# A change to a kernel

A Trainium2 kernel in Tile for eight cores. Each change is traced through the code before it is run; then its result is given, and at the end why.

## The inputs

From the reference program:

~~~python
kernel_name = 'mk_vit_tower_d1_tok_img768_r4_f9647e'
~~~

The reference program's inputs, by name, type and shape, before any split over the cores:

~~~text
x: bfloat16 [16, 3, 96, 96]
L0_tok_conv_w: bfloat16 [192, 3, 16, 16]
L0_tok_conv_b: bfloat16 [192]
L0_tok_pos_table: bfloat16 [1024, 192]
L0_attn_norm1_w: bfloat16 [192]
L0_attn_in_proj_W: bfloat16 [192, 1025]
L0_attn_conv_w: bfloat16 [640, 4]
L0_attn_conv_b: bfloat16 [640]
L0_attn_dt_bias: bfloat16 [1]
L0_attn_A_log: bfloat16 [1]
L0_attn_D: bfloat16 [1]
L0_attn_ssm_norm_w: bfloat16 [384]
L0_attn_out_proj_W: bfloat16 [384, 192]
L0_attn_norm2_w: bfloat16 [192]
L0_attn_mlp_W1: bfloat16 [192, 768]
L0_attn_mlp_W2: bfloat16 [768, 192]
L0_ffn_Wg: bfloat16 [192, 8]
L0_ffn_W1: bfloat16 [8, 192, 384]
L0_ffn_b1: bfloat16 [8, 384]
L0_ffn_W2: bfloat16 [8, 384, 192]
L0_ffn_b2: bfloat16 [8, 192]
~~~

## The kernel

This version passes the check below.

~~~python
import numpy as np
import concourse.bass as bass
from concourse import mybir
BF = mybir.dt.bfloat16
F32 = mybir.dt.float32
AF = mybir.ActivationFunctionType
OP = mybir.AluOpType
ET = mybir.EngineType
U = 76
G1 = 40
EPS = 1e-5
def input_shard_spec():
    return {"x": (("core_a", "core_b", "hbm"), None, None, None)}
def _consts():
    repa = np.zeros((128, U), np.float32)
    repb = np.zeros((128, U), np.float32)
    eq = np.zeros((128, U), np.float32)
    for im in range(2):
        o = im * G1
        for a in range(36):
            ph, pw = a // 6, a % 6
            (repb if pw >= 3 else repa)[(36 if ph >= 3 else 0) + a, o + a] = 1.0
            repa[72, o + a] = 1.0
            eq[o + a, o + a] = 1.0
    return np.concatenate([repa, repb, eq], axis=1)
def kernel(tc, ins, outs):
    nc = tc.nc
    V, S, P, PE, Y = nc.vector, nc.scalar, nc.gpsimd, nc.tensor, nc.sync
    import ml_dtypes
    cst_d = nc.inline_tensor(_consts().astype(ml_dtypes.bfloat16), name="cst_tab")
    NC = 3 * U
    with tc.sbuf_pool(name="sb", bufs=1) as sb, tc.psum_pool(name="ps", bufs=1) as ps, \
            tc.manual_schedule(engines={ET.PE, ET.Activation, ET.SP, ET.DVE, ET.Pool}):
        def st(shape, dt=BF, name=None):
            return sb.tile(shape, dt, name=name)
        def pt(shape, tag, dt=F32):
            return ps.tile(shape, dt, name=tag, tag=tag)
        def im2(ap):
            return ap.rearrange("p ... (b l) -> p ... b l", b=2)
        S.preload_act_table_set("softplus")
        cst = st([128, NC], name="cst")
        xs = st([112, 16 * U], name="xs")
        cw = st([96, 2, 768], name="cw")
        posb = st([73, 384], name="posb")
        wi = st([96, 2, 1025], name="wi")
        wd = st([96, 2], name="wd")
        cwk = st([128, 5, 4], name="cwk")
        cb = st([1, 640], name="cb")
        sc = st([U, 3], name="sc")
        n1 = st([96, 2], name="n1")
        n2 = st([96, 2], name="n2")
        nw = st([128, 3], name="nw")
        wo = st([128, 3, 192], name="wo")
        w1 = st([96, 2, 768], name="w1")
        w2 = st([128, 6, 192], name="w2")
        wg = st([96, 2, 8], name="wg")
        ew1 = st([97, 8, 2, 384], name="ew1")
        ew2 = st([128, 8, 3, 192], name="ew2")
        eb2 = st([8, 192], name="eb2")
        z0 = st([128, 512], name="z0")
        ones = st([128, 128], name="ones")
        V.memset(z0[:], 0.0)
        V.memset(ones[:], 1.0)
        V.memset(xs[0:32, 576:16 * G1], 0.0)
        V.memset(xs[32:64, :], 0.0)
        x = ins["x"]
        cwd = ins["L0_tok_conv_w"][:, :, :, :].rearrange("(a p) c i j -> p a (c i j)", p=96)
        pos = ins["L0_tok_pos_table"][:, :]
        def loadx(q, c, b):
            q.dma_start(out=xs[c * 16:(c + 1) * 16, b * 16 * G1:b * 16 * G1 + 576].rearrange("p (h w) -> p h w", h=6),
                        in_=x[b, c, :, :].rearrange("(ph i) w -> i ph w", i=16))
        Y.dma_start(out=cw[:, 0, :], in_=cwd[:, 0, :])
        Y.dma_start(out=cw[:, 1, :], in_=cwd[:, 1, :])
        for c in (1, 2):
            for b in range(2):
                loadx(Y, c, b)
        Y.dma_start(out=posb[72:73, 0:192], in_=ins["L0_tok_conv_b"][:].unsqueeze(0))
        Y.dma_start(out=cst[:], in_=cst_d[:, :])
        Y.dma_start(out=wd[:], in_=ins["L0_attn_in_proj_W"][:, 1024:1025].rearrange("(p c) n -> p (c n)", c=2))
        Y.dma_start(out=n1[:], in_=ins["L0_attn_norm1_w"][:].rearrange("(p c) -> p c", c=2))
        Y.dma_start(out=sc[:, 0:1], in_=ins["L0_attn_A_log"][:].unsqueeze(0).to_broadcast([U, 1]))
        Y.dma_start(out=sc[:, 2:3], in_=ins["L0_attn_dt_bias"][:].unsqueeze(0).to_broadcast([U, 1]))
        Y.dma_start(out=wi[:], in_=ins["L0_attn_in_proj_W"][:, :].rearrange("(p c) n -> p c n", c=2))
        Y.dma_start(out=cb[:], in_=ins["L0_attn_conv_b"][:].unsqueeze(0))
        Y.dma_start(out=sc[:, 1:2], in_=ins["L0_attn_D"][:].unsqueeze(0).to_broadcast([U, 1]))
        Y.dma_start(out=wo[:], in_=ins["L0_attn_out_proj_W"][:, :].rearrange("(c p) n -> p c n", c=3))
        Y.dma_start(out=nw[:], in_=ins["L0_attn_ssm_norm_w"][:].rearrange("(c p) -> p c", c=3))
        Y.dma_start(out=n2[:], in_=ins["L0_attn_norm2_w"][:].rearrange("(p c) -> p c", c=2))
        Y.dma_start(out=w1[:], in_=ins["L0_attn_mlp_W1"][:, :].rearrange("(p c) n -> p c n", c=2))
        Y.dma_start(out=w2[:], in_=ins["L0_attn_mlp_W2"][:, :].rearrange("(p c) n -> p c n", c=6))
        Y.dma_start(out=wg[:], in_=ins["L0_ffn_Wg"][:, :].rearrange("(p c) n -> p c n", c=2))
        Y.dma_start(out=eb2[:], in_=ins["L0_ffn_b2"][:, :])
        Y.dma_start(out=ew1[96:97, :, 0, :], in_=ins["L0_ffn_b1"][:, :].unsqueeze(0))
        for h in range(2):
            es = slice(4 * h, 4 * h + 4)
            Y.dma_start(out=ew1[0:96, es, :, :], in_=ins["L0_ffn_W1"][es, :, :].rearrange("e (p c) n -> p e c n", c=2))
        for h in range(2):
            es = slice(4 * h, 4 * h + 4)
            Y.dma_start(out=ew2[:, es, :, :], in_=ins["L0_ffn_W2"][es, :, :].rearrange("e (p c) n -> p e c n", c=3))
        loadx(P, 0, 0)
        loadx(P, 0, 1)
        ident = st([128, 128], name="ident")
        P.affine_select(ident[:], ones[:], [[-1, 128]], OP.is_equal, 0.0, base=0, channel_multiplier=1)
        idU = ident[0:U, 0:U]
        P.dma_start(out=cwk[:], in_=ins["L0_attn_conv_w"][:, :].rearrange("(q p) k -> p q k", p=128))
        for o in range(2):
            P.dma_start(out=posb[36 * o:36 * o + 36, :],
                        in_=bass.AP(pos.tensor, o * 32 * 192, [[160 * 192, 6], [5 * 192, 6], [1, 384]]))
        repA = cst[0:73, 0:U]
        repB = cst[0:72, U:2 * U]
        eq = cst[0:U, 2 * U:3 * U]
        bW = pt([128, 512], "bW")
        def warm(n, cols=128):
            for _ in range(n):
                PE.matmul(bW[:, 0:cols], z0[:, 0:128], z0[:, 0:cols], start=True, stop=True, skip_group_check=True)
        mh = st([U, 1], F32, name="mh")
        V.memset(mh[:], -0.5)
        ee = st([U, 1], F32, name="ee")
        V.memset(ee[:], float(np.e))
        onf = st([U, U], F32, name="onf")
        V.memset(onf[:], 1.0)
        xr = st([128, 5, U + 3], name="xr")
        V.memset(xr[:, :, 0:3], 0.0)
        hg = st([128, 8, 3, U], name="hg")
        V.memset(hg[:, :, :, 36:G1], 0.0)
        xF = st([97, 2, U], name="xF")
        V.memset(xF[96:97, :, :], 1.0)
        def pow_rs(a, name):
            r = st([U, 1], F32, name=name)
            P.tensor_tensor(r[:], a, mh[:], OP.pow)
            return r
        def rstd(v, name, scale=1.0, add=EPS):
            a = st([U, 1], F32, name=name + "a")
            V.tensor_scalar(a[:], v, scale, add, OP.mult, OP.add)
            return pow_rs(a[:], name)
        dg = st([128, 5, 4, 128], name="dg")
        cwf = st([128, 5, 4], F32, name="cwf")
        def mkdg(eng, q, ks=range(4)):
            for k in ks:
                if eng is S:
                    S.activation(dg[:, q, k, :], ident[:], AF.Copy, scale=cwf[:, q, k:k + 1])
                else:
                    V.tensor_scalar(dg[:, q, k, :], ident[:], cwk[:, q, k:k + 1], None, OP.mult)
        pws = [pt([128, 8, 96], f"b{h}", BF) for h in range(3)]
        for h in range(3):
            PE.matmul(pws[h][:].rearrange("p j o -> p (j o)").bitcast(F32), z0[:, 0:128], z0[:, 0:384], start=True, stop=True)
        warm(2, 512)
        warm(1)
        wT = st([112, 8, 192], name="wT")
        for a in range(2):
            for j in range(8):
                for u in range(2):
                    bank = pws[0] if a == 0 else pws[1 + j // 4]
                    PE.transpose(bank[u * 64:u * 64 + 48, j, :], cw[:, a, u * 8 + j:768:16], ident[0:96, 0:96])
        warm(5)
        V.tensor_copy(wT[:, :, 0:96], pws[0][0:112, :, :])
        V.tensor_copy(xs[64:112, 0:16 * U - 8], xs[0:48, 8:16 * U])
        V.tensor_copy(cwf[:], cwk[:])
        mkdg(V, 3)
        mkdg(V, 4)
        mkdg(V, 1, range(2))
        S.copy(wT[:, 0:4, 96:192], pws[1][0:112, 0:4, :])
        S.copy(wT[:, 4:8, 96:192], pws[2][0:112, 4:8, :])
        mkdg(S, 0)
        scf = st([U, 3], F32, name="scf")
        wdn = st([96, 2], F32, name="wdn")
        P.tensor_tensor(wdn[:], wd[:], n1[:], OP.mult)
        P.tensor_copy(scf[:, 0:1], sc[:, 0:1])
        aexp = st([U, 1], F32, name="aexp")
        P.tensor_tensor(aexp[:], ee[:], scf[:, 0:1], OP.pow)
        dwd = st([96, 2, 96], name="dwd")
        pwB = pt([U, 2, 96], "b3")
        wB = st([U, 192], name="wB")
        H = pt([U, 192], "bH")
        for i, j in enumerate((0, 1, 2, 3, 4, 5, 6, 7)):
            PE.matmul(H[:], xs[:, j:16 * U:16], wT[:, j, :], start=(i == 0), stop=False)
        PE.matmul(H[:], repB, posb[0:72, 192:384], start=False, stop=False)
        PE.matmul(H[:], repA, posb[0:73, 0:192], start=False, stop=True)
        for c in range(2):
            S.activation(dwd[:, c, :], ident[0:96, 0:96], AF.Copy, scale=wdn[:, c:c + 1])
        warm(6)
        for c in range(2):
            PE.matmul(pwB[:, c, :], ones[0:96, 0:U], dwd[:, c, :], start=True, stop=True)
        mkdg(S, 1, range(2, 3))
        S.copy(wB[:].rearrange("t (p c) -> t c p", c=2), pwB[:])
        mkdg(S, 1, range(3, 4))
        mkdg(S, 2, range(1))
        warm(14)
        st1 = st([U, 6], F32, name="st1")
        mv1 = st([U, 2], F32, name="mv1")
        V.bn_stats(st1[:], H[:])
        V.bn_aggr(mv1[:], st1[:])
        r2 = rstd(mv1[:, 1:2], "r2", 1.0 + EPS, EPS * EPS)
        d2 = st([U, U], name="d2")
        P.tensor_scalar(d2[:], idU, r2[:, 0:1], 1.0, OP.mult, OP.mult)
        hc = st([U, 192], name="hc")
        V.tensor_scalar(hc[:], H[:], mv1[:, 0:1], None, OP.subtract)
        junk0 = st([U, 192], name="junk0")
        sdt = st([U, 1], F32, name="sdt")
        V.scalar_tensor_tensor(junk0[:], H[:], mv1[:, 0:1], wB[:], OP.subtract, OP.mult, accum_out=sdt[:])
        V.tensor_copy(scf[:, 2:3], sc[:, 2:3])
        pT = pt([96, 2, U], "b0")
        hcv = hc[:].rearrange("t (p c) -> t c p", c=2)
        for c in range(2):
            PE.matmul(pT[:, c, :], hcv[:, c, :], idU, start=True, stop=True)
        hF = st([96, 2, U], name="hF")
        warm(6)
        V.tensor_tensor(hF[:], pT[:], n1[:].unsqueeze(2).to_broadcast([96, 2, U]), OP.mult)
        dtc = st([U, 1], F32, name="dtc")
        S.activation(dtc[:], sdt[:], AF.Softplus, scale=r2[:, 0:1], bias=scf[:, 2:3])
        S.preload_act_table_set("silu_and_others")
        pr = pt([128, 5, U], "b2")
        pR2 = pt([128, U], "b1")
        PE.matmul(pR2[:], ones[0:U, 0:128], d2[:], start=True, stop=True)
        for q in (3, 4):
            for c in range(2):
                PE.matmul(pr[:, q, :], wi[:, c, 384 + q * 128:512 + q * 128], hF[:, c, :], start=(c == 0), stop=(c == 1))
        for q in (0, 1, 2):
            for c in range(2):
                PE.matmul(pr[:, q, :], wi[:, c, 384 + q * 128:512 + q * 128], hF[:, c, :], start=(c == 0), stop=(c == 1))
        pBC = pt([128, 2, U], "b4")
        for q in range(2):
            PE.matmul(pBC[:, q, :], cb[0:1, 384 + q * 128:512 + q * 128], ones[0:1, 0:U], start=(q == 0), stop=False, skip_group_check=True)
        pX = pt([U, 384], "b5")
        PE.matmul(pX[:], ones[0:1, 0:U], cb[0:1, 0:384], start=True, stop=False, skip_group_check=True)
        r2B = st([128, U], F32, name="r2B")
        V.tensor_copy(r2B[:], pR2[:])
        for k in (1, 2):
            P.tensor_scalar(dg[:, 2, k, :], ident[:], cwf[:, 2, k:k + 1], 1.0, OP.mult, OP.mult)
        eA = st([U, 1], F32, name="eA")
        av = st([U, 1], F32, name="av")
        V.tensor_scalar(eA[:], dtc[:], aexp[:, 0:1], -1.0, OP.mult, OP.mult)
        P.tensor_tensor(av[:], ee[:], eA[:], OP.pow)
        def rb(n):
            return r2B[:].unsqueeze(1).to_broadcast([128, n, U])
        V.tensor_tensor(xr[:, 3:5, 3:], pr[:, 3:5, :], rb(2), OP.mult)
        V.tensor_tensor(xr[:, 0:3, 3:], pr[:, 0:3, :], rb(3), OP.mult)
        mkdg(V, 2, range(3, 4))
        pz = pt([128, 3, U], "b3")
        for c3 in range(2):
            for c in range(2):
                PE.matmul(pz[:, c3, :], wi[:, c, c3 * 128:c3 * 128 + 128], hF[:, c, :], start=(c == 0), stop=(c == 1))
        for q in range(2):
            for k in range(4):
                PE.matmul(pBC[:, q, :], dg[:, 3 + q, k, :], xr[:, 3 + q, k:k + U], start=False, stop=(q == 1 and k == 3), skip_group_check=True)
        for c in range(2):
            PE.matmul(pz[:, 2, :], wi[:, c, 256:384], hF[:, c, :], start=(c == 0), stop=(c == 1))
        dav = st([U, U], F32, name="dav")
        V.tensor_scalar(dav[:], eq, av[:, 0:1], None, OP.mult)
        ddt = st([U, U], F32, name="ddt")
        V.tensor_scalar(ddt[:], eq, dtc[:, 0:1], None, OP.mult)
        P.tensor_copy(scf[:, 1:2], sc[:, 1:2])
        dI = st([U, U], name="dI")
        P.tensor_scalar(dI[:], eq, scf[:, 1:2], 1.0, OP.mult, OP.mult)
        sB = st([128, 2, U], name="sB")
        S.activation(sB[:], pBC[:], AF.Silu)
        paB = pt([U, U], "b0")
        for q in range(3):
            if q == 2:
                PE.matmul(paB[:], onf[:], dav[:], start=True, stop=True)
            for k in range(4):
                PE.matmul(pX[:, q * 128:(q + 1) * 128], xr[:, q, k:k + U], dg[:, q, k, :], start=False, stop=(k == 3), skip_group_check=True)
        zt = st([128, 3, U], name="zt")
        V.tensor_tensor(zt[:], pz[:], rb(3), OP.mult)
        Q = st([U, U], F32, name="Q")
        V.tensor_tensor_scan(Q[:], paB[:], ddt[:], 0.0, OP.mult, OP.add)
        pG = pt([U, U], "b4")
        PE.matmul(pG[:], sB[:, 0, :], sB[:, 1, :], start=True, stop=True)
        M = st([U, U], name="M")
        V.tensor_tensor(M[:], pG[:], Q[:], OP.mult)
        py = pt([128, 3, U], "b2")
        sX = st([U, 384], name="sX")
        sZ = st([128, 3, U], name="sZ")
        for c in range(3):
            if c == 2:
                S.activation(sZ[:], zt[:], AF.Silu)
            S.activation(sX[:, c * 128:c * 128 + 128], pX[:, c * 128:c * 128 + 128], AF.Silu)
        S.preload_act_table_set("gelu_and_others")
        warm(4)
        for c in range(3):
            PE.matmul(py[:, c, :], sX[:, c * 128:c * 128 + 128], dI[:], start=True, stop=False)
            PE.matmul(py[:, c, :], sX[:, c * 128:c * 128 + 128], M[:], start=False, stop=True)
        warm(5)
        g = st([128, 3, U], name="g")
        V.tensor_tensor(g[:], py[:], sZ[:], OP.mult)
        sq = st([128, 3, U], name="sq")
        V.tensor_tensor(sq[:], g[:], g[:], OP.mult)
        nwf = st([128, 3], F32, name="nwf")
        P.tensor_copy(nwf[:], nw[:])
        wop = st([128, 3, 192], name="wop")
        for c in range(3):
            P.tensor_scalar(wop[:, c, :], wo[:, c, :], nwf[:, c:c + 1], 1.0, OP.mult, OP.mult)
        a1 = st([U, 1], F32, name="a1")
        P.tensor_scalar(a1[:], mv1[:, 1:2], 1.0, EPS, OP.mult, OP.add)
        r1 = pow_rs(a1[:], "r1")
        suu = st([U, 1], F32, name="suu")
        P.tensor_scalar(suu[:], mv1[:, 1:2], r1[:, 0:1], r1[:, 0:1], OP.mult, OP.mult)
        suu2 = st([U, 1], F32, name="suu2")
        P.tensor_scalar(suu2[:], suu[:], 1.0, EPS, OP.mult, OP.add)
        idf = st([U, U], F32, name="idf")
        P.tensor_copy(idf[:], idU)
        iot = st([U, 8], F32, name="iot")
        P.iota(iot[:], [[1, 8]], base=0, channel_multiplier=0, allow_small_or_imprecise_dtypes=True)
        u = st([U, 192], name="u")
        V.tensor_scalar(u[:], hc[:], r1[:, 0:1], None, OP.mult)
        pmo = pt([U, 192], "b3")
        for c in range(3):
            PE.matmul(pmo[:], g[:, c, :], wop[:, c, :], start=(c == 0), stop=(c == 2))
        pss = pt([U, 1], "b1")
        for c in range(3):
            PE.matmul(pss[:], sq[:, c, :], ones[:, 0:1], start=(c == 0), stop=(c == 2))
        wgs = pt([96, 8], "b0")
        for c in range(2):
            PE.matmul(wgs[:], ones[0:96, 0:96], wg[:, c, :], start=(c == 0), stop=(c == 1))
        warm(12)
        a3 = st([U, 1], F32, name="a3")
        V.tensor_scalar(a3[:], pss[:], 1.0 / 384, EPS, OP.mult, OP.add)
        r3 = pow_rs(a3[:], "r3")
        mo = st([U, 192], name="mo")
        S.copy(mo[:], pmo[:])
        junk = st([U, 192], name="junk")
        smm = st([U, 1], F32, name="smm")
        S.activation(junk[:], pmo[:], AF.Square, scale=float(192 ** -0.5), accum_out=smm[:])
        junk2 = st([U, 192], name="junk2")
        sum_ = st([U, 1], F32, name="sum_")
        V.scalar_tensor_tensor(junk2[:], mo[:], 2.0 / 192, u[:], OP.mult, OP.mult, accum_out=sum_[:])
        d3 = st([U, U], name="d3")
        V.tensor_scalar(d3[:], idU, r3[:, 0:1], None, OP.mult)
        t1 = st([U, 1], F32, name="t1")
        V.tensor_scalar(t1[:], smm[:], r3[:, 0:1], sum_[:, 0:1], OP.mult, OP.add)
        a4 = st([U, 1], F32, name="a4")
        V.tensor_scalar(a4[:], t1[:], r3[:, 0:1], suu2[:, 0:1], OP.mult, OP.add)
        r4 = pow_rs(a4[:], "r4")
        pR = pt([96, 2, U], "b4")
        uv = u[:].rearrange("t (p c) -> t c p", c=2)
        mov = mo[:].rearrange("t (p c) -> t c p", c=2)
        for c in range(2):
            PE.matmul(pR[:, c, :], uv[:, c, :], idU, start=True, stop=False)
            PE.matmul(pR[:, c, :], mov[:, c, :], d3[:], start=False, stop=True)
        rF = st([96, 2, U], name="rF")
        V.tensor_tensor(rF[:], pR[:], n2[:].unsqueeze(2).to_broadcast([96, 2, U]), OP.mult)
        wgc = st([96, 2, 8], F32, name="wgc")
        for c in range(2):
            V.scalar_tensor_tensor(wgc[:, c, :], wgs[:], -1.0 / 192, wg[:, c, :], OP.mult, OP.add)
        d4 = st([U, U], name="d4")
        V.tensor_scalar(d4[:], idU, r4[:, 0:1], None, OP.mult)
        gm = st([128, 6, U], name="gm")
        pms = []
        for h in range(2):
            pm = pt([128, 3, U], f"b{5 - 5 * h}")
            pass
            pms.append(pm)
            for k in range(3):
                c6 = 3 * h + k
                for c in range(2):
                    PE.matmul(pm[:, k, :], w1[:, c, c6:768:6], rF[:, c, :], start=(c == 0), stop=(c == 1))
        pR4 = pt([128, U], "b2")
        PE.matmul(pR4[:], ones[0:U, 0:128], d4[:], start=True, stop=True)
        pmc = st([128, 6, U], name="pmc")
        for h in range(2):
            S.copy(pmc[:, 3 * h:3 * h + 3, :], pms[h][:])
        pmr = st([128, 6, U], name="pmr")
        for h in range(2):
            V.tensor_tensor(pmr[:, 3 * h:3 * h + 3, :], pmc[:, 3 * h:3 * h + 3, :], pR4[:].unsqueeze(1).to_broadcast([128, 3, U]), OP.mult)
            S.activation(gm[:, 3 * h:3 * h + 3, :], pmr[:, 3 * h:3 * h + 3, :], AF.Gelu)
        warm(8)
        for c6 in range(6):
            PE.matmul(H[:], gm[:, c6, :], w2[:, c6, :], start=False, stop=(c6 == 5), skip_group_check=True)
        st2 = st([U, 6], F32, name="st2")
        mv2 = st([U, 2], F32, name="mv2")
        half = st([8, 8, 128], name="half")
        P.memset(half[:], 0.5)
        sel = st([8, 8, 128], name="sel")
        P.affine_select(sel[:], half[:], [[-1, 8], [0, 128]], OP.is_equal, 0.0, base=0, channel_multiplier=1)
        eb2h = st([8, 192], name="eb2h")
        P.tensor_scalar(eb2h[:], eb2[:], 0.5, 1.0, OP.mult, OP.mult)
        V.bn_stats(st2[:], H[:])
        V.bn_aggr(mv2[:], st2[:])
        r5 = rstd(mv2[:, 1:2], "r5")
        h32 = st([U, 192], F32, name="h32")
        S.copy(h32[:], H[:])
        ph32 = pt([96, 2, U], "b2")
        h32v = h32[:].rearrange("t (p c) -> t c p", c=2)
        warm(8)
        for c in range(2):
            PE.transpose(ph32[:, c, :], h32v[:, c, :], idf[:])
        hT = st([96, 2, U], F32, name="hT")
        S.copy(hT[:], ph32[:])
        hc2 = st([U, 192], name="hc2")
        V.tensor_scalar(hc2[:], h32[:], mv2[:, 0:1], None, OP.subtract)
        pg = pt([U, 8], "b3")
        d5 = st([U, U], name="d5")
        V.tensor_scalar(d5[:], idU, r5[:, 0:1], None, OP.mult)
        warm(8)
        pL = pt([96, 2, U], "b4")
        hc2v = hc2[:].rearrange("t (p c) -> t c p", c=2)
        for c in range(2):
            PE.matmul(pL[:, c, :], hc2v[:, c, :], d5[:], start=True, stop=True)
        for c in range(2):
            PE.matmul(pg[:], hT[:, c, :], wgc[:, c, :], start=(c == 0), stop=(c == 1))
        warm(3)
        m8 = st([U, 8], F32, name="m8")
        V.tensor_copy(xF[0:96, :, :], pL[:])
        V.max(m8[:], pg[:])
        i8 = st([U, 8], mybir.dt.uint32, name="i8")
        dm = st([U, 1], F32, name="dm")
        V.tensor_scalar(dm[:], m8[:, 1:2], m8[:, 0:1], 0.5, OP.subtract, OP.mult)
        V.max_index(i8[:], m8[:], pg[:])
        e1 = st([U, 8], F32, name="e1")
        V.tensor_scalar(e1[:], iot[:], i8[:, 0:1], None, OP.is_equal)
        msk = st([U, 8], F32, name="msk")
        V.scalar_tensor_tensor(msk[:], iot[:], i8[:, 1:2], e1[:], OP.is_equal, OP.add)
        dif = st([U, 8], F32, name="dif")
        V.scalar_tensor_tensor(dif[:], iot[:], i8[:, 1:2], e1[:], OP.is_equal, OP.subtract)
        thg = st([U, 1], F32, name="thg")
        S.activation(thg[:], dm[:], AF.Tanh, scale=r5[:, 0:1])
        gw = st([U, 8], name="gw")
        V.scalar_tensor_tensor(gw[:], dif[:], thg[:, 0:1], msk[:], OP.mult, OP.add)
        he = st([128, 8, 3, 2, 36], name="he")
        gT = st([8, U], name="gT")
        def real(ap):
            return bass.AP(ap.tensor, ap.offset, [*ap.ap[:-1], [G1, 2], [1, 36]])
        def up(q):
            ph = pt([128, 2, 3, 72], ("b5", "b0", "b1", "bW")[q])
            for e2_ in range(2):
                e = 2 * q + e2_
                for c3 in range(3):
                    PE.matmul(ph[:, e2_, c3, :], ew1[0:97, e, 0, c3:384:3], real(xF[0:97, 0, :]), start=True, stop=False)
                    PE.matmul(ph[:, e2_, c3, :], ew1[0:96, e, 1, c3:384:3], real(xF[0:96, 1, :]), start=False, stop=True)
            S.activation(he[:, 2 * q:2 * q + 2, :, :, :], ph[:].rearrange("p e c (b l) -> p e c b l", b=2), AF.Gelu)
        pBs = []
        for q in range(3):
            up(q)
        pgT = pt([8, U], "b3", BF)
        PE.transpose(pgT[:], gw[:], idU)
        V.tensor_copy(gT[:], pgT[:])
        up(3)
        for h in range(2):
            pB = pt([128, 4, 2, 36], ("b2", "b4")[h])
            pBs.append(pB)
            for e in range(4):
                PE.matmul(pB[:, e, :, :], sel[:, 4 * h + e, :], real(gT[:, :]), start=True, stop=True)
        PE.matmul(H[:], gT[:], eb2h[:], start=False, stop=False, skip_group_check=True)
        for e in range(8):
            V.tensor_tensor(real(hg[:, e, :, :]), he[:, e, :, :, :], pBs[e // 4][:, e % 4, :, :].unsqueeze(1).to_broadcast([128, 3, 2, 36]), OP.mult)
            for c3 in range(3):
                PE.matmul(H[:], hg[:, e, c3, :], ew2[:, e, c3, :], start=False, stop=(e == 7 and c3 == 2), skip_group_check=True)
        mine = st([U, 192], name="mine")
        V.tensor_copy(mine[:], H[:])
        every = st([U // 2, 8, 384], name="every")
        with tc.collective(replica_groups=[list(range(8))], shared_outs=[every[:]], sems=1) as cc:
            (recv,) = cc.sems
            cc.remote_dma_broadcast_einops(every[:], mine[:], remote_sem=recv, repeat="R (q two) f -> S q R (two f)", sizes={"two": 2})
            cc.wait_inc(recv, 16, acquire=[every[:]])
        for b, q in ((0, Y), (1, Y)):
            q.dma_start(out=outs[0][b:16:2, :, :].rearrange("r (q two) d -> q r (two d)", two=2),
                        in_=every[G1 // 2 * b:G1 // 2 * b + 18, :, :])
~~~

## The check

Each version is built for the chip and then run in the instruction-level simulator with its race detector on. The run must end, and the outputs must be finite and agree with the reference within bounds. A version can fail by a data race, a semaphore race, a deadlock, NaN or inf, wrong values, a read of memory that it has not written, or a refusal by the build. The simulator fills memory that was never written with NaN and refuses most reads of bytes that still belong to an earlier tile. Tile gives a tile its slot at its first write; tiles of one tag take their slots in the order in which the code first writes them, while other ready work may be reordered; a deadlock over slots is found when the kernel is built. The race detector takes semaphore waits and drains, with what follows from them, as order. Queue order serves between TensorE's matmuls and transposes, except in the row-tile case below; on another engine it does not order a compute instruction's write after an earlier compute instruction's read, whatever the distance. It also counts as data races, when nothing orders them, two engines on one PSUM bank and 32-partition quadrant, reads included; two matmuls from different row tiles of one tiling mode into one bank and quadrant; and two Pool instructions in which different Q7 cores both read or both write the same 16 partitions, the cores being counted from each operand's start partition. A wait on an engine's compute instruction covers its earlier compute instructions. Most reads of SBUF or PSUM bytes last written under another tensor's name are refused, padding included.

## Change 1, to the kernel above

~~~diff
--- before.py
+++ after.py
@@ -447,11 +447,24 @@
                 PE.matmul(H[:], hg[:, e, c3, :], ew2[:, e, c3, :], start=False, stop=(e == 7 and c3 == 2), skip_group_check=True)
         mine = st([U, 192], name="mine")
         V.tensor_copy(mine[:], H[:])
-        every = st([U // 2, 8, 384], name="every")
-        with tc.collective(replica_groups=[list(range(8))], shared_outs=[every[:]], sems=1) as cc:
+        every = nc.dram_tensor("every", (16, 36, 192), BF, kind="Internal")
+        from concourse.kernels.custom_comms.operand import get_peer_info
+        from concourse.libnrt import ArmIdentity
+        place = {}
+        for k in range(128):
+            arm = ArmIdentity(k, n=128)
+            place[arm.logical] = arm.pa
+        with tc.collective(replica_groups=[list(range(8))], shared_outs=[every[:, :, :]], sems=1) as cc:
             (recv,) = cc.sems
-            cc.remote_dma_broadcast_einops(every[:], mine[:], remote_sem=recv, repeat="R (q two) f -> S q R (two f)", sizes={"two": 2})
-            cc.wait_inc(recv, 16, acquire=[every[:]])
-        for b, q in ((0, Y), (1, Y)):
-            q.dma_start(out=outs[0][b:16:2, :, :].rearrange("r (q two) d -> q r (two d)", two=2),
-                        in_=every[G1 // 2 * b:G1 // 2 * b + 18, :, :])
+            for arm in tc.SwitchCoreId([ET.Pool], n=128):
+                r = arm.logical % 8
+                base = arm.logical - r
+                dst = place[base]
+                peer = get_peer_info(arm.pa, dst)
+                for b in range(2):
+                    cc.remote_dma(every[2 * r + b, :, :], mine[G1 * b:G1 * b + 36, :], remote_sem=recv,
+                                  pid=dst.pnc, routing_id=dst.rid, dma_engine_mask=peer.peer_dma_mask)
+                if r == 0:
+                    total = sum(2 * bin(get_peer_info(place[base + q], dst).peer_dma_mask).count("1") for q in range(8))
+                    cc.wait_inc(recv, total, acquire=[every[:, :, :]])
+        Y.dma_start(out=outs[0][:, :, :].rearrange("b l d -> (b l d)"), in_=every[:, :, :].rearrange("b l d -> (b l d)"))
~~~

### Trace

1. Hunks in the diff's order.
- `every` changes from an SBUF tile `[38, 8, 384]` to an Internal DRAM tensor `(16, 36, 192)`, bf16.
- Two imports and a table `place` from logical core number to physical address, 128 entries.
- The broadcast by `cc.remote_dma_broadcast_einops` goes. In its place a Pool-side `SwitchCoreId` has 128 arms, each issuing two `cc.remote_dma` calls towards one core `dst`.
- `cc.wait_inc(recv, 16, ...)` goes. A wait for `total` stands under `if r == 0`.
- Two SBUF-to-output DMAs on `Y` become one DRAM-to-DRAM DMA on `Y`, outside the switch.

2. Shapes of the sends. `mine` is `[76, 192]`. For b = 0 the source is rows 0..35, for b = 1 rows 40..75; each is 36 by 192. The destination `every[2 * r + b, :, :]` is 36 by 192. r = 0 fills entries 0 and 1, r = 3 fills 6 and 7, r = 7 fills 14 and 15. The 16 entries are each named once, and the padding rows 36..39 are not sent. No bounds question remains.

3. Does the layout still match the output? The old code took rank r and image b to `outs[0][b:16:2]` at index r, so batch 2r + b, with row pairs q restored by `(q two)`. The new code places the same data at entry 2r + b with tokens in order, and the last DMA copies flat, 16 * 36 * 192 = 110592 elements on both sides. On a core that holds all 16 entries the values are the old ones.

4. Is `mine` ready when Pool sends it? `V.tensor_copy(mine[:], H[:])` is the one writer and the sends name `mine` directly as their source. Tile derives that read-after-write and puts the semaphore in. `mine` has its own slot in a `bufs=1` pool and no later tile takes the name, so the source bytes are not reused.

5. Who receives? In each arm `base = arm.logical - r` and `dst = place[base]`. For logical 0, r = 0 and base = 0; for logical 5, r = 5 and base = 0; for logical 7, base = 0. In the group of 8 all 16 transfers go to logical core 0. The destination arguments are `pid=dst.pnc, routing_id=dst.rid`, with no second destination and no loop over receivers. The removed broadcast had `S q R`, which filled `every` on each of the eight cores; that is the point at which the new version differs in substance.

6. The count at the receiver. Each sender's two DMAs use the mask of `get_peer_info(arm.pa, dst)`. The receiver sums `2 * popcount` over the same pairs, `place[base + q]` to `dst`, for q = 0..7, the self-send included. If each engine in a mask adds one, the sum is exact and includes all transfers. The old constant 16 for eight senders was the count of a different call, whose increments need not be per engine here. The Trainium skill's DMA page says each participating engine posts a strongly ordered +1 for an ordinary DMA, and that only the full count means the data landed; the unit used by `remote_dma` itself is not among the printed lines. No mismatch is shown.

7. Does a semaphore wait hang anywhere? Cores 1 to 7 execute arms in which `if r == 0` is false at trace time, so they emit no wait. Core 0 waits for senders that depend on nothing from core 0 beyond what the collective itself arranges. No cycle appears in the printed lines.

8. Order on core 0 between the arrivals and the last DMA. The wait has `acquire=[every[:, :, :]]`, and `Y.dma_start(... in_=every[:, :, :] ...)` follows the collective. The read depends on the acquire that Pool performs, which stands after `recv` reaches `total`. On core 0 the copy therefore reads landed bytes.

9. Order and contents on cores 1 to 7. The `Y.dma_start` stands outside both the switch and the `r == 0` test, so all eight cores run it. The question is who writes `every` on core 5 before the read. The old SBUF `every` was filled by the broadcast; the new DRAM `every` is allocated with `kind="Internal"` and has no initial contents. The local code has no write to it: the arm for r = 5 sends to `every` at core 0, through `pid` and `routing_id`. No other core's arm addresses core 5. So on core 5 all 221184 bytes are unwritten when `Y` reads them.

10. Could those bytes be reached in some other way? HBM is shared by a pair of cores as a store, but `every` is one allocation per core's program and the sends choose the receiver explicitly, so nothing makes core 0's copy appear as core 5's `every`. The last DMA takes the local tensor. The suspicion is followed to the failure: the simulator's fill for unwritten memory is NaN, and a DMA copy passes it through to `outs[0]` on cores 1 to 7, all 16 images.

11. Does the check look at those cores? The passing code makes the complete output on each core, and only `x` has a shard spec, so the output is a replicated one. Whether the comparison takes one core's copy is not shown. If only logical core 0 were compared and the simulator did not object to the copy itself, the version would survive. The check's wording, finite outputs and no use of unwritten memory, speaks against that.

12. Remaining places. The operands of the last DMA are DRAM to DRAM on the SP queue, the same dtype, contiguous, which is legal for a hardware-generated DMA. The Pool queue touches no PSUM in the new lines. A start at partition 40 concerns a DMA source and carries no quadrant condition. SBUF use falls with the removed `every` tile.

13. Weighing. Layout, bounds and the core-0 wait close. The fault certain on every schedule is that seven cores copy an Internal DRAM tensor that nobody fills for them. It can be reported as a never-written read, but the fill is NaN and a plain copy is the one consumer, so NaN in the output is the more likely first sign. The remaining chance of a pass lies in a check that uses only core 0's output. Forecast: failure by NaN in the outputs of cores 1 to 7.

Verdict before the run: it produces NaN or inf (chance of passing: 24 in 100).

### Result

The version produced NaN or inf.

~~~text
concourse.bass_interp.WorkerFailure: Worker process crashed during simulation: 2 (exit code 1), 6 (exit code 1), 8 (exit code 1)
Worker 2 raised bass_rust.NonfiniteError: every has 110592 nan elements, 100%
(The other workers' errors are in this exception's `raised`, and on stderr.)
~~~

## Trying a fix

Steps 5 and 9 found it: `dst = place[base]` serves one receiver, so on worker 2 all 110592 elements of `every`, 100%, are NaN. Each core must receive all sixteen blocks and announce its own count; guarding only the output DMA would leave seven outputs unwritten.

~~~diff
--- before.py
+++ after.py
@@ -460,11 +460,11 @@
                 r = arm.logical % 8
                 base = arm.logical - r
-                dst = place[base]
-                peer = get_peer_info(arm.pa, dst)
-                for b in range(2):
-                    cc.remote_dma(every[2 * r + b, :, :], mine[G1 * b:G1 * b + 36, :], remote_sem=recv,
-                                  pid=dst.pnc, routing_id=dst.rid, dma_engine_mask=peer.peer_dma_mask)
-                if r == 0:
-                    total = sum(2 * bin(get_peer_info(place[base + q], dst).peer_dma_mask).count("1") for q in range(8))
-                    cc.wait_inc(recv, total, acquire=[every[:, :, :]])
+                for to in range(8):
+                    dst = place[base + to]
+                    peer = get_peer_info(arm.pa, dst)
+                    for b in range(2):
+                        cc.remote_dma(every[2 * r + b, :, :], mine[G1 * b:G1 * b + 36, :], remote_sem=recv,
+                                      pid=dst.pnc, routing_id=dst.rid, dma_engine_mask=peer.peer_dma_mask)
+                total = sum(2 * bin(get_peer_info(place[base + q], arm.pa).peer_dma_mask).count("1") for q in range(8))
+                cc.wait_inc(recv, total, acquire=[every[:, :, :]])
         Y.dma_start(out=outs[0][:, :, :].rearrange("b l d -> (b l d)"), in_=every[:, :, :].rearrange("b l d -> (b l d)"))
~~~

Each core now receives two blocks from each of eight senders, so `every` is filled everywhere, and the copy after the join waits for the announced count. The risks are the unit in which `remote_dma` raises `recv`, masks that differ between pairs of cores, and sixteen sends in each of 128 arms. A wrong count would have been hidden by the NaN. The first fault should go, and a pass is more likely than not. Chance of passing: 66 in 100.

The patched version passed the check.

The pass confirms that `every` is now filled wherever it is copied, and supports the per-pair counts; the patched version was not run on a chip. The patch cures the fault, but gives up gathering on one core: each core issues sixteen sends instead of two. "Each core must receive all sixteen blocks" holds only while every core copies `every`. No run shows that the check needs outputs from cores 1 to 7.

## Why change 1 failed

The rule comes from the code and the check's text: a buffer has to be filled on each core that reads it. An announced count supplies no bytes: `cc.wait_inc` in the `r == 0` arm, to which the join merely pads the other arms, orders the copy after a count and fills nothing. Before the change the `S q R` broadcast filled `every` on all eight cores, so a copy run on each of them had its data.

On a chip the seven cores would copy leftover HBM bytes into their outputs, while core 0's result would be right.

The trace in hindsight. Step 9 decided it: no arm addresses core 5, so its local `every` is unwritten when `Y` reads it. Step 8 is false at "the acquire that Pool performs": `cc.wait_inc` executes nothing on Pool by default, and the `Y` copy itself waits. Step 7's "so they emit no wait" is false for the same reason: the copy stands after the join, so on every core it waits for the largest count over the arms, up to which the join pads cores 1 to 7. Step 10's "a DMA copy passes it through to `outs[0]`" and step 13's "NaN in the outputs" are false as to the place: the error names `every`. Step 11 left open which cores are compared; the patched version fills all eight and does not settle it. Step 13's "The remaining chance of a pass lies in a check that uses only core 0's output" is incomplete: it drops step 11's second condition, that the simulator does not object to the copy itself, and the simulator did object. The way step 6 forms `total` is supported by the patched version's pass, which uses the same sum for each receiver.

To carry over. When a broadcast becomes a gather to one core, list each core's own writers of the receive buffer, and check that every read left outside the per-core branch has one on all the cores that run it.
